# A change to a kernel

A Trainium2 kernel in raw Bass. Each change is traced through the code before it is run; then its result is given, and at the end why.

## The inputs

From the reference program:

~~~python
kernel_name = 'mk_adj_resnorm_d2_adj_r2_372e08'
_drawn_inputs = setup_inputs
def setup_inputs(seed: int=0):
    np.random.seed(seed)
    _w = jnp.asarray
    def _rec_inputs():
        import jax
        import jax.numpy as jnp
        _gk = jax.random.key(seed)
        x = -0.0004776 + 1.001 * jax.random.normal(jax.random.fold_in(_gk, 1), (1354, 512), jnp.float32)
        _a = jax.random.bernoulli(jax.random.fold_in(_gk, 2), 0.0118168, (1354, 1354))
        _a = jnp.logical_or(_a, jnp.eye(1354, dtype=bool))
        _af = _a.astype(jnp.float32)
        adj = _af
        return (x, adj)
    x, adj = _rec_inputs()
    def _L0_gnn_setup():
        import jax, jax.numpy as jnp
        import numpy as np
        N, H, E, HEADS = (1500, 512, 10000, 8)
        DK = H // HEADS
        key = jax.random.key(seed)
        k1, k2, k3, k4 = jax.random.split(key, 4)
        inst_feature = jax.random.normal(k1, (N, H), dtype=jnp.float32)
        rel_pair_index = jax.random.randint(k2, (E, 2), 0, N, dtype=jnp.int64)
        agg = jnp.zeros((N, N), dtype=jnp.float32)
        agg = agg.at[rel_pair_index[:, 0], rel_pair_index[:, 1]].set(1.0)
        agg = agg.at[jnp.arange(N), jnp.arange(N)].set(1.0)
        std = float(np.sqrt(2.0 / (H + DK)))
        Wq = jax.random.normal(k3, (H, H), dtype=jnp.float32) * std
        Wk = jax.random.normal(k4, (H, H), dtype=jnp.float32) * std
        bq = jnp.zeros((H,), dtype=jnp.float32)
        bk = jnp.zeros((H,), dtype=jnp.float32)
        return {'inst_feature': inst_feature, 'aggregator_matrix': agg, 'rel_pair_index': rel_pair_index, 'Wq': Wq, 'bq': bq, 'Wk': Wk, 'bk': bk}
    _L0_gnn_all = _L0_gnn_setup()
    _L0_gnn_in = {k: v for k, v in _L0_gnn_all.items() if k in ('rel_pair_index', 'Wq', 'bq', 'Wk', 'bk')}
    del _L0_gnn_all
    def _L1_gnn_setup():
        import jax, jax.numpy as jnp
        import numpy as np
        N = 4096
        D = 512
        def adjacent_mat(adj):
            adj = adj + jnp.eye(adj.shape[0], dtype=adj.dtype)
            deg = jnp.sum(adj, axis=1)
            dinv = jnp.where(deg > 0, deg ** (-0.5), 0.0).astype(adj.dtype)
            return dinv[:, None] * adj * dinv[None, :]
        key = jax.random.key(seed)
        k1, k2 = jax.random.split(key)
        x = jax.random.normal(k1, (N, D), dtype=jnp.float32)
        Coefficient2 = 1e-08 * jnp.ones((N, N), dtype=jnp.float32)
        A = jax.random.uniform(k2, (N, N), dtype=jnp.float32)
        return {'x': x, 'Coefficient2': Coefficient2, 'A': A}
    _L1_gnn_all = _L1_gnn_setup()
    _L1_gnn_in = {k: v for k, v in _L1_gnn_all.items() if k in ()}
    del _L1_gnn_all
    return {'x': x, 'adj': adj, 'L0_gnn_rel_pair_index': _L0_gnn_in['rel_pair_index'], 'L0_gnn_Wq': _L0_gnn_in['Wq'], 'L0_gnn_bq': _L0_gnn_in['bq'], 'L0_gnn_Wk': _L0_gnn_in['Wk'], 'L0_gnn_bk': _L0_gnn_in['bk']}
def setup_inputs(seed=0):
    import zlib
    import numpy as np
    out = dict(_drawn_inputs(seed))
    spreads = {'L0_gnn_bq': (0.0, 0.8), 'L0_gnn_bk': (0.0, 0.8)}
    factors = {'L0_gnn_Wq': 4.81, 'L0_gnn_Wk': 4.595}
    for name, (base, spread) in spreads.items():
        noise = np.random.default_rng([zlib.crc32(name.encode()), seed]).standard_normal(out[name].shape)
        drawn = base * np.exp(spread * noise) if base else spread * noise
        out[name] = jnp.asarray(drawn.astype(out[name].dtype))
    for name, factor in factors.items():
        out[name] = (out[name] * factor).astype(out[name].dtype)
    return out
~~~

## The kernel

This version passes the check below. Parts that the changes do not touch are left out, as marked.

~~~python
import concourse.bass as bass
from concourse import mybir
from concourse.alu_op_type import AluOpType as ALU
from contextlib import ExitStack
import numpy as np
ACT = mybir.ActivationFunctionType
AX = mybir.AxisListType
f32, bf16, f16, i32 = mybir.dt.float32, mybir.dt.bfloat16, mybir.dt.float16, mybir.dt.int32
P = 128
N, H = 1354, 512
HEADS = 8
DK = H // HEADS
E = 10000
C = -(-N // P)
NP = C * P
TAIL = N - (C - 1) * P
EC = -(-E // P)
EFULL = E // EC
EREST = E - EFULL * EC
HC = H // P
STAGES = 3
DIAG = 1e-7
EPS = 1e-5
E_ZERO = float(np.exp(-DIAG))
FAR = 1e30
XS, ZS = 2048.0, 64.0
EXPONENT = 0x7F800000
TOP = 127 + 14 + 127
GROUP_A = list(range(0, 6))
GROUP_B = list(range(6, C))
X_LOADS = [(0, 3), (3, 7), (7, C)]
BLOCK = 16
ECP = -(-EC // BLOCK) * BLOCK
HU = H + 3
PARTS = [(0, 6), (6, 9), (9, C)]
AHEAD = list(range(0, 5))
BESIDE = list(range(5, C))
BEFORE_LOOP1B, IN_LOOP2, IN_LOOP3, IN_LOOP4 = 1, 2, 1, 1
ROWS_V = (1, 3, 5)
ROWS_S = tuple(r for r in range(C) if r not in ROWS_V)
SUB, OBJ, USED, SUB1, KEY = range(5)
EX_S, EX_0, EX_D, EX_ONE, EX_FIRST, EX_N = 0, HEADS, 2 * HEADS, 3 * HEADS, 3 * HEADS + 1, 3 * HEADS + 2
class Steps:
    def __init__(self, eng, sem, base=0, by=1):
        self.eng, self.sem, self.base, self.by, self.n = eng, sem, base, by, 0
    def __call__(self, instruction):
        instruction.then_inc(self.sem, self.by)
        self.n += self.by
        self.eng.wait_ge(self.sem, self.base + self.n)
PACK_STEPS, SCORE_STEPS, LOOP2_STEPS, ROW_STEPS, LOOP3_STEPS, SUM_STEPS = 5, 3, 12, 12, 17, 3
LOOP4_STEPS, TOTAL_STEPS = 18, 2
def build(nc, x, adj, adj_t, pairs, wq_t, bq, wk_t, bk, out):
    ctx = ExitStack()
    with ctx:
        ctx.enter_context(nc.allow_non_contiguous_dma(reason="the adjacency's diagonal"))
        def sb(name, shape, dt):
            return ctx.enter_context(nc.sbuf_tensor(name, shape, dt))
        def sem(name):
            return ctx.enter_context(nc.semaphore(name))
        at = sb("at", [P, C, NP], f16)
        bm = sb("bm", [P, C, NP], f16)
        xs = sb("xs", [P, C, H], f32)
        u = sb("u", [P, C, HU], f32)
        terms = sb("terms", [P, 2, C, H], f16)
        work = sb("work", [P, ECP * P], f16)
        stage = sb("stage", [P, STAGES * NP], f32)
        gath = sb("gath", [P, 2, H], f32)
        gath_u = sb("gath_u", [P, HU], f32)
        gath_t = sb("gath_t", [P, 2, HC, P], f32)
        biases = sb("biases", [1, 2, H], f32)
# ... lines 71 to 80 left out
        row_x = words[:, 18 * P + 3 * H:18 * P + 4 * H]
        row_x0 = words[:, 18 * P + 4 * H:18 * P + 5 * H]
        stg = stage[:, :].rearrange("p (s n) -> p s n", s=STAGES)
        w_sb = stage[:, 0:2 * HC * H].rearrange("p (w c n) -> p w c n", w=2, c=HC)
        pair_rows = stage[:, 0:2 * N].rearrange("p (w n) -> p w n", w=2)
        bm_e = stage[:, 2 * N:2 * N + NP // 2].bitcast(f16)
        node_row = stage[:, 2 * N + NP // 2:2 * N + NP].bitcast(f16)
        ident = sb("ident", [P, P], f32)
        ident16 = sb("ident16", [P, P], f16)
        ones = sb("ones", [P, P], f32)
        ones16 = sb("ones16", [P, P], f16)
        above16 = sb("above16", [P, P], f16)
        slot_row = sb("slot_row", [P, P], f16)
        slot_id = sb("slot_id", [P, EC], f32)
        raw = sb("raw", [P, EC, 2], i32)
        pf = sb("pf", [P, EC, 2], f32)
        pg = sb("pg", [P, EC, 2], f32)
        ok = sb("ok", [P, EC], f32)
        ok2 = sb("ok2", [P, EC], f32)
        at_idx = sb("at_idx", [P, EC], i32)
        kept = sb("kept", [P, EC], f32)
        code = sb("code", [P, EC, 3], f16)
        rank = sb("rank", [P, EC], f32)
        onecol = sb("onecol", [P, EC], f32)
        total16 = sb("total16", [P, 1], f16)
        base = sb("base", [P, 2], f32)
        count_i = sb("count_i", [P, 2], i32)
        tiles_i = sb("tiles_i", [P, 1], i32)
        slots = sb("slots", [P, EC, 5], f32)
        scores = sb("scores", [P, EC, HEADS], f32)
        exps = sb("exps", [P, EC, EX_N], f32)
        so = sb("so", [P, 5], f32)
        so_i = sb("so_i", [P, 2], i32)
        other = sb("other", [P, 2], f32)
        ahead = sb("ahead", [P, 1], f32)
        earlier = sb("earlier", [P, 4], f32)
        slot_col = sb("slot_col", [P, P], f32)
        same = sb("same", [P, P], f32)
        same_row = sb("same_row", [P, P], f32)
        same_key = sb("same_key", [P, P], f32)
        s8 = sb("s8", [P, HEADS], f32)
        s_other = sb("s_other", [P, HEADS], f32)
        m8 = sb("m8", [P, HEADS], f32)
        m_new = sb("m_new", [P, HEADS], f32)
        ex = sb("ex", [P, EX_N], f32)
        ex_other = sb("ex_other", [P, EX_N], f32)
        z_sum = sb("z_sum", [P, EX_N], f32)
        zz = sb("zz", [P, HEADS], f32)
        shares = sb("shares", [P, 3, HEADS], f32)
        wcd = sb("wcd", [P, 3], f32)
        coef = sb("coef", [P, 5], f32)
        change = sb("change", [P, EC, 1], f32)
        spot = sb("spot", [P, 3], f32)
        spot_i = sb("spot_i", [P, 1], i32)
        one_z = sb("one_z", [P, C], f32)
        ratio = sb("ratio", [P, C], f32)
        a_ii = sb("a_ii", [P, C], f32)
        row_a = sb("row_a", [P, C], f32)
        col_a = sb("col_a", [P, C], f32)
        squares = sb("squares", [P, 2, C], f32)
        roots = sb("roots", [P, 2, C], f32)
        inverse = sb("inverse", [P, 2, C], f32)
        dinv_x = sb("dinv_x", [P, C], f32)
        dinv_z = sb("dinv_z", [P, C], f32)
        peak = sb("peak", [P, 5], f32)
        peak_i = sb("peak_i", [1, 4], i32)
        scale = sb("scale", [P, 2], f32)
        stats = sb("stats", [P, C, 6], f32)
# ... lines 149 to 154 left out
        ps = ctx.enter_context(nc.psum_tensor("ps", [P, 8, 512], f32))
        u_rows = nc.dram_tensor("u_rows", [N, HU], f32).ap()
        x1_rows = nc.dram_tensor("x1_rows", [N + P, H], f32).ap()
        v_rows = nc.dram_tensor("v_rows", [EC * P, H], f32).ap()
# ... lines 159 to 168 left out
        pool_step = sem("pool_step")
        pool_passed = sem("pool_passed")
        idx_ready = sem("idx_ready")
        kept_in = sem("kept_in")
# ... lines 173 to 192 left out
        u_stored = sem("u_stored")
        nodes_ready = sem("nodes_ready")
        x1_stored = sem("x1_stored")
        l1_step = sem("l1_step")
        score_step = sem("score_step")
        l1_onehot = sem("l1_onehot")
        l1_packed = sem("l1_packed")
        l1_slots = sem("l1_slots")
        idx_taken = sem("idx_taken")
        l1_sub = sem("l1_sub")
        l1_obj = sem("l1_obj")
# ... lines 204 to 238 left out
        l4_x1 = sem("l4_x1")
        l4_x0 = sem("l4_x0")
        l4_bm = sem("l4_bm")
        l4_dz = sem("l4_dz")
        l4_done = sem("l4_done")
# ... lines 244 to 268 left out
        x_rows = x[0:(C - 1) * P, :].rearrange("(c p) d -> p c d", p=P)
        adj_flat = adj_t.rearrange("a b -> (a b)").rearrange("(n o) -> n o", o=1)
        def ax_bank(i):
            return i if i < 8 else i - 3
        def rows_cast(eng, r):
            if r in ROWS_V:
                eng.wait_ge(rows_v, ROWS_V.index(r) + 1)
            else:
                eng.wait_ge(rows_s, ROWS_S.index(r) + 1)
        def loop_tiles(eng):
            eng.wait_ge(tiles_ready, 1)
            return eng.value_load(tiles_i[0:1, 0:1], min_val=1, max_val=EC)
        block = ctx.enter_context(nc.Block())
        @block.sync
        def _(sp):
# ... lines 284 to 292 left out
            for k in range(C):
# ... lines 294 to 296 left out
                rows = P if k < C - 1 else TAIL
                sp.dma_start(stg[0:rows, k % STAGES, 0:N], adj_t[k * P:k * P + rows, :]).then_inc(stage_in[k % STAGES], 16)
            sp.dma_start(a_ii[:, 0:C - 1].rearrange("p (c o) -> p c o", o=1), bass.AP(tensor=adj_t.tensor, offset=0, ap=[[N + 1, P], [P * (N + 1), C - 1], [1, 1]])).then_inc(aii_in, 16)
            sp.dma_start(a_ii[0:TAIL, C - 1:C],
                         bass.AP(tensor=adj_t.tensor, offset=(C - 1) * P * (N + 1), ap=[[N + 1, TAIL], [1, 1]])).then_inc(aii_in, 16)
            sp.dma_start(biases[0:1, 0, :], bq.rearrange("(o n) -> o n", o=1)).then_inc(bias_in, 16)
            sp.dma_start(biases[0:1, 1, :], bk.rearrange("(o n) -> o n", o=1)).then_inc(bias_in, 16)
            for r in range(C):
# ... lines 305 to 310 left out
                rows = P if r < C - 1 else TAIL
                sp.dma_start(stg[0:rows, n % STAGES, 0:N], adj[r * P:r * P + rows, :]).then_inc(stage_in[n % STAGES], 16)
            sp.wait_ge(rows_s, len(ROWS_S))
            sp.wait_ge(rows_v, len(ROWS_V))
            sp.dma_start(w_sb[:, 0, :, :], wq_t.rearrange("(c p) n -> p c n", p=P)).then_inc(w_in, 16)
            sp.dma_start(w_sb[:, 1, :, :], wk_t.rearrange("(c p) n -> p c n", p=P)).then_inc(w_in, 16)
            for m, (lo, hi) in enumerate(PARTS):
# ... lines 318 to 321 left out
                for i in range(lo, hi):
                    rows = P if i < C - 1 else TAIL
                    sp.wait_ge(x1_ready, i + 1)
                    sp.dma_start(x1_rows[i * P:i * P + rows, :], xs[0:rows, i, :]).then_inc(x1_stored, 16)
            tiles = loop_tiles(sp)
            sp.wait_ge(x1_fixed, tiles * 16)
            sp.sem_inc(s_passed, 1)
            sp.wait_ge(xt_lo, C)
            for i in range(C):
                rows = P if i < C - 1 else TAIL
                sp.dma_start(xs[0:rows, i, :], x1_rows[i * P:i * P + rows, :]).then_inc(x1_in, 16)
            for i in range(C):
                rows = P if i < C - 1 else TAIL
                sp.wait_ge(scaled, i + 1)
                sp.dma_start(out[i * P:i * P + rows, :], xs[0:rows, i, :]).then_inc(out_done, 16)
            sp.wait_ge(out_done, 16 * C)
        @block.gpsimd
        def _(pool):
            step = Steps(pool, pool_step)
            for t in (ident, ident16, above16):
                v = 1.0 if t is above16 else 0.0
                pool.memset(t[:, :], v).then_inc(pool_step, 1)
                step.n += 1
            pool.wait_ge(pool_step, step.n)
            for t in (ident, ident16):
                pool.affine_select(out=t[:, :], in_=t[:, :], compare_op=ALU.not_equal, fill=1.0, base=0,
                                   pattern=[[-1, P]], channel_multiplier=1).then_inc(consts, 1)
            pool.affine_select(out=above16[:, :], in_=above16[:, :], compare_op=ALU.is_gt, fill=0.0, base=0,
                               pattern=[[1, P]], channel_multiplier=-1).then_inc(consts, 1)
            imp = dict(allow_small_or_imprecise_dtypes=True)
            pool.iota(slot_row[:, :], pattern=[[1, P]], base=1, channel_multiplier=0, **imp).then_inc(consts, 1)
            pool.iota(slot_id[:, :], pattern=[[P, EC]], base=0, channel_multiplier=1, **imp).then_inc(consts, 1)
            pool.iota(slot_col[:, :], pattern=[[1, P]], base=0, channel_multiplier=0, **imp).then_inc(consts, 1)
            pool.wait_ge(idx_ready, 1)
            for c in range(EC):
                pool.indirect_dma_start(out=kept[:, c:c + 1], out_offset=None, in_=adj_flat,
                                        in_offset=bass.IndirectOffsetOnAxis(ap=at_idx[:, c:c + 1], axis=0)).then_inc(kept_in, 16)
            def pool_wait(signal, value):
                pool.wait_ge(signal, value)
                pool.sem_inc(pool_passed, 1)
            tiles = loop_tiles(pool)
            def take_indices(t, n):
                pool.tensor_copy(so_i[:, :], slots[:, bass.ds(t, 1), 0:2].rearrange("p o f -> p (o f)")).then_inc(idx_taken, 1)
                pool_wait(idx_taken, n)
            def gather_x(w, done):
                pool.indirect_dma_start(out=gath[:, w, :], out_offset=None, in_=x,
                                        in_offset=bass.IndirectOffsetOnAxis(ap=so_i[:, w:w + 1], axis=0)).then_inc(done, 16)
            with pool.Fori(0, tiles) as t:
                pool_wait(l1_slots, t + 1)
                take_indices(t, t + 1)
                gather_x(1, l1_obj)
                gather_x(0, l1_sub)
                pool_wait(l1_tile, t + 2)
            pool.wait_ge(u_stored, 16 * C)
            pool.sem_inc(pool_passed, 1)
            with pool.Fori(0, tiles) as t:
                take_indices(t, tiles + t + 1)
                pool.indirect_dma_start(out=gath_u[:, :], out_offset=None, in_=u_rows,
                                        in_offset=bass.IndirectOffsetOnAxis(ap=so_i[:, 0:1], axis=0)).then_inc(l3_u, 16)
                gather_x(1, l3_obj)
                gather_x(0, l3_sub)
                pool_wait(l3_tile, t + 1)
                pool.dma_start(v_rows[bass.ts(t, P), :], prod).then_inc(v_stored, 16)
                pool_wait(v_stored, t * 16 + 16)
                pool.sem_inc(prod_free, 1)
            pool.iota(node_row, pattern=[[1, NP]], base=0, channel_multiplier=0, **imp).then_inc(nodes_ready, 1)
            pool.wait_ge(x1_stored, 16 * C)
            pool.sem_inc(pool_passed, 1)
            with pool.Fori(0, tiles) as t:
                pool_wait(l4_tile, t + 1)
                take_indices(t, tiles * 2 + t + 1)
                pool.indirect_dma_start(out=row_x0, out_offset=None, in_=x1_rows[0:N, :],
                                        in_offset=bass.IndirectOffsetOnAxis(ap=so_i[:, 0:1], axis=0)).then_inc(l4_x0, 16)
                for w, matrix in ((0, adj), (1, adj_t)):
                    pool.indirect_dma_start(out=pair_rows[:, w, :], out_offset=None, in_=matrix,
                                            in_offset=bass.IndirectOffsetOnAxis(ap=so_i[:, 0:1], axis=0)).then_inc(l4_bm, 16)
                with pool.Fori(0, tiles) as o:
                    pool.dma_start(v_other, v_rows[bass.ts(o, P), :]).then_inc(l4_v, 16)
                    pool_wait(l4_sum, t * tiles + o + 1)
                pool_wait(l4_x0, t * 16 + 16)
                pool_wait(l4_x1, t + 1)
                pool.indirect_dma_start(out=x1_rows, out_offset=bass.IndirectOffsetOnAxis(ap=spot_i[:, 0:1], axis=0),
                                        in_=row_x, in_offset=None).then_inc(x1_fixed, 16)
                pool_wait(x1_fixed, t * 16 + 16)
                pool.sem_inc(row_free, 1)
        @block.scalar
        def _(act):
            act.wait_ge(scale_ready, 1)
            for k in range(C):
                act.activation(terms[:, 0, k, :], xs[:, k, :], ACT.Copy, scale=scale[:, 0:1]).then_inc(x_hi, 1)
                if k % 2 == 0:
                    act.wait_ge(stage_in[k % STAGES], 16 * (k // STAGES + 1))
                    rows = P if k < C - 1 else TAIL
                    if k == C - 1:
                        act.wait_ge(pads, 11)
                    act.activation(at[0:rows, k, 0:N], stg[0:rows, k % STAGES, 0:N], ACT.Copy,
                                   accum_out=col_a[0:rows, k:k + 1]).then_inc(at_even, 1)
            def ax_evacuate(i, bank):
                act.wait_ge(ax_done, i + 1)
                act.activation(u[:, i, 0:H], ps[:, bank, :], ACT.Copy, scale=scale[:, 1:2]).then_inc(ax_out, 1)
            def adj_rows(r):
                n = C + r
                rows = P if r < C - 1 else TAIL
                act.wait_ge(stage_in[n % STAGES], 16 * (n // STAGES + 1))
                act.activation(bm[0:rows, r, 0:N], stg[0:rows, n % STAGES, 0:N], ACT.Copy,
                               accum_out=row_a[0:rows, r:r + 1]).then_inc(rows_s, 1)
            for r in (0, 2, 4):
                adj_rows(r)
            for i in GROUP_A:
                ax_evacuate(i, i)
            def roots_of(m):
                lo, hi = PARTS[m]
                act.wait_ge(var0, m + 1)
                act.activation(roots[:, :, lo:hi], squares[:, :, lo:hi], ACT.Sqrt).then_inc(std0, 1)
            def dense_norm(m):
                act.wait_ge(nmr_ready, m + 1)
                for i in range(*PARTS[m]):
                    act.activation(xs[:, i, :], xs[:, i, :], ACT.Identity, scale=inverse[:, 0, i:i + 1],
                                   bias=nmr[:, i:i + 1]).then_inc(x1_ready, 1)
            def high_terms(m):
                act.wait_ge(x1_ready, PARTS[m][1])
                for i in range(*PARTS[m]):
                    act.activation(terms[:, 0, i, :], xs[:, i, :], ACT.Copy, scale=dinv_x[:, i:i + 1]).then_inc(xt_hi, 1)
# ... lines 445 to 463 left out
            def bx_evacuate(i):
                act.wait_ge(bx_done, i + 1)
                act.activation(u[:, i, 0:H], ps[:, i % 5, :], ACT.Copy).then_inc(bx_out, 1)
# ... lines 467 to 482 left out
            act.activation(warm[:, :], warm[:, :], ACT.Sqrt).then_inc(warmed, 1)
            for i in BESIDE[:-IN_LOOP4]:
                bx_evacuate(i)
            with act.Fori(0, tiles) as t:
                act.wait_ge(l4_var, t + 1)
                act.activation(coef[:, 4:5], coef[:, 3:4], ACT.Sqrt, bias=eps_c[:, 0:1]).then_inc(l4_root, 1)
                with act.If(t < 1):
                    for i in BESIDE[-IN_LOOP4:]:
                        bx_evacuate(i)
            for i in range(C):
# ... lines 493 to 498 left out
        def _(pe):
            def together_step(k, first, last, bank_free, ready, matrix, done, chunks=GROUP_A):
                ready(k)
                for i in chunks:
                    if first:
                        bank_free(i)
                    for s in range(2):
                        m = pe.matmul(ps[:, i, :], matrix[:, k, i * P:(i + 1) * P], terms[:, s, k, :],
                                      start=first and s == 0, stop=last and s == 1)
                    if last:
                        m.then_inc(done, 1)
            def in_turn(first, last, bank_free, bank_of, matrix, done):
                def one_chunk(i):
                    bank_free(i)
                    for k in range(C):
                        for s in range(2):
                            m = pe.matmul(ps[:, bass.ds(bank_of(i), 1), :].rearrange("p o d -> p (o d)"),
                                          matrix[:, k, bass.ts(i, P)], terms[:, s, k, :],
                                          start=(k == 0 and s == 0), stop=(k == C - 1 and s == 1))
                    m.then_inc(done, 1)
                if last - first == 1:
                    one_chunk(first)
                else:
                    with pe.Fori(first, last) as i:
                        one_chunk(i)
            pe.wait_ge(consts, 6)
            pe.wait_ge(peak_found, 1)
            pe.transpose(ps[0:1, 7, 0:P], peak[:, 0:1], ident[:, :]).then_inc(peak_row, 1)
            pe.wait_ge(pads, 11)
            pe.wait_ge(scale_found, 1)
            pe.matmul(ps[:, 7, P:P + 2], ones[0:1, :], peak_i[0:1, 2:4].bitcast(f32), start=True, stop=True).then_inc(scale_row, 1)
            for k in range(C):
                pe.wait_ge(at_odd if k % 2 else at_even, k // 2 + 1)
                together_step(k, k == 0, k == C - 1, lambda i: None, lambda k: pe.wait_ge(x_lo, k + 1), at, ax_done)
            in_turn(6, 8, lambda i: None, lambda i: i, at, ax_done)
            in_turn(8, C, lambda i: pe.wait_ge(ax_out, i - 2), lambda i: i - 3, at, ax_done)
            pe.wait_ge(ax_out, 5)
            def bx_step(k):
                together_step(k, k == 0, k == C - 1, lambda i: None, lambda k: pe.wait_ge(xt_lo, k + 1), bm, bx_done, AHEAD)
            def bx_chunks(first, n):
                for i in BESIDE[first:first + n]:
                    in_turn(i, i + 1, lambda i: pe.wait_ge(bx_out, i - 4), lambda i: i % 5, bm, bx_done)
            for k in range(0, 7):
                pe.wait_ge(bm_ready, k + 1)
                bx_step(k)
            pe.wait_ge(base_in, 1)
            pe.wait_ge(ax_out, C)
            pe.matmul(ps[:, 5, 0:1], above16[:, :], total16[:, :], start=True, stop=True)
            pe.matmul(ps[:, 5, 1:2], ones16[:, :], total16[:, :], start=True, stop=True).then_inc(base_done, 1)
            pe.wait_ge(bm_ready, C)
            for k in range(7, C):
                bx_step(k)
            tiles = loop_tiles(pe)
            with pe.Fori(0, tiles) as t:
                for c in range(EC):
                    if c % BLOCK == 0:
                        pe.wait_ge(l1_onehot, t * (ECP // BLOCK) + c // BLOCK + 1)
                    m = pe.matmul(ps[:, 7, 0:3], onehot[:, c // BLOCK, :, c % BLOCK], code[:, c, :], start=(c == 0), stop=(c == EC - 1))
                m.then_inc(l1_packed, 1)
            pe.wait_ge(w_in, 32)
            pe.wait_ge(bias_in, 32)
            bx_chunks(0, BEFORE_LOOP1B)
            with pe.Fori(0, tiles) as t:
                pe.wait_ge(l1_tile, t + 1)
                for w, got in ((1, l1_obj), (0, l1_sub)):
                    pe.wait_ge(got, 16 * t + 16)
                    for c in range(HC):
                        m = pe.transpose(ps[:, 5 if w else 7, c * P:(c + 1) * P], gath[:, w, c * P:(c + 1) * P], ident[:, :])
                    m.then_inc(l1_turned, 1)
                for n, (w, done) in enumerate(((1, l1_k), (0, l1_q))):
                    pe.matmul(ps[:, 5 + w, :], ones[0:1, :], biases[0:1, w, :], start=True, stop=False)
                    pe.wait_ge(l1_turned_sb, 2 * t + 1 + n)
                    for c in range(HC):
                        m = pe.matmul(ps[:, 5 + w, :], gath_t[:, w, c, :], w_sb[:, w, c, :], start=False, stop=(c == HC - 1))
                    m.then_inc(done, 1)
            with pe.Fori(0, tiles) as t:
                with pe.Fori(0, tiles) as o:
                    pe.wait_ge(id_diag, t * tiles + o + 1)
                    pe.matmul(ps[:, 7, 0:2 * P], ones[:, :], words[:, 8 * P:10 * P], start=True, stop=True).then_inc(id_row, 1)
                    pe.wait_ge(s_diag, t * tiles + o + 1)
                    for g in range(2):
                        m = pe.matmul(ps[:, 5 + g, :], ones[:, :], words[:, g * 512:(g + 1) * 512], start=True, stop=True)
                    m.then_inc(s_row, 1)
                with pe.If(t < 1):
                    bx_chunks(BEFORE_LOOP1B, IN_LOOP2)
            with pe.Fori(0, tiles) as t:
                pe.wait_ge(l3_diag, t + 1)
                pe.matmul(ps[:, 7, 0:P], ones[:, :], diag[:, 8, :], start=True, stop=True).then_inc(l3_row, 1)
                with pe.Fori(0, tiles) as o:
                    pe.wait_ge(l3_same, t * tiles + o + 1)
                    pe.matmul(ps[:, 6, 0:EX_N], same[:, :], ex_other[:, :], start=True, stop=True).then_inc(l3_sum, 1)
                with pe.If(t < 1):
                    bx_chunks(BEFORE_LOOP1B + IN_LOOP2, IN_LOOP3)
            placed = BEFORE_LOOP1B + IN_LOOP2 + IN_LOOP3
            bx_chunks(placed, len(BESIDE) - placed - IN_LOOP4)
            def change_product(c, done, added, before):
                if c >= 2:
                    pe.wait_ge(added, before + c - 1)
                for s in range(2):
                    m = pe.matmul(ps[:, 6 + c % 2, :], bm_e[:, c * P:(c + 1) * P], dz[:, s, :], start=(s == 0), stop=(s == 1))
                m.then_inc(done, 1)
            with pe.Fori(0, tiles) as t:
                with pe.If(t > 0):
                    pe.wait_ge(l4_dz, t + 1)
                    for c in range(C):
                        change_product(c, l4_done, l4_added, t * C)
                pe.wait_ge(l4_diag, t + 1)
                pe.matmul(ps[:, 7, 0:P], ones[:, :], diag[:, 8, :], start=True, stop=True).then_inc(l4_row, 1)
                with pe.Fori(0, tiles) as o:
                    pe.wait_ge(l4_v, (t * tiles + o) * 16 + 16)
                    pe.wait_ge(l4_same, t * tiles + o + 1)
                    pe.matmul(ps[:, 6, :], same[:, :], v_other, start=True, stop=True).then_inc(l4_sum, 1)
                with pe.If(t < 1):
                    bx_chunks(len(BESIDE) - IN_LOOP4, IN_LOOP4)
            pe.wait_ge(l4_dz, tiles + 1)
            change_product(0, last_done, last_added, 0)
            change_product(1, last_done, last_added, 0)
            pe.wait_ge(bx_out, C)
            for k in range(C):
                if k + 2 < C:
                    change_product(k + 2, last_done, last_added, 0)
                together_step(k, k == 0, k == C - 1, lambda i: None, lambda k: pe.wait_ge(zt_lo, k + 1), at, y_done)
            pe.wait_ge(last_added, C)
            in_turn(6, 8, lambda i: None, lambda i: i, at, y_done)
            in_turn(8, C, lambda i: pe.wait_ge(y_added, i - 7), lambda i: i - 8, at, y_done)
        @block.vector
        def _(dve):
# ... lines 626 to 632 left out
            dve.memset(at[:, C - 1, :], 0.0).then_inc(pads, 1)
            dve.memset(at[:, 0:C - 1, N:NP], 0.0).then_inc(pads, 1)
            dve.memset(bm[:, C - 1, :], 0.0).then_inc(pads, 1)
            dve.memset(bm[:, 0:C - 1, N:NP], 0.0).then_inc(pads, 1)
            dve.memset(ones[:, :], 1.0).then_inc(pads, 1)
            dve.sem_inc(prod_free, 1)
            dve.sem_inc(row_free, 1)
            dve.sem_inc(l1_tile, 1)
            dve.sem_inc(l4_dz, 1)
            dve.sem_inc(l4_done, C)
            dve.sem_inc(l4_added, C)
            main(dve.memset(ones16[:, :], 1.0))
            main(dve.memset(onecol[:, :], 1.0))
# ... lines 646 to 668 left out
            main(dve.tensor_reduce(peak[0:1, 4:5], ps[0:1, 7, 0:P], AX.X, ALU.max))
            main(dve.tensor_scalar(peak_i[:, 0:1], peak[0:1, 4:5].bitcast(i32), EXPONENT, None, ALU.bitwise_and))
            main(dve.tensor_scalar(peak_i[:, 1:2], peak_i[:, 0:1], float(32 << 23), None, ALU.max))
            main(dve.tensor_scalar(peak_i[:, 2:3], peak_i[:, 1:2], -1.0, float(TOP << 23), ALU.mult, ALU.add))
# ... lines 673 to 687 left out
            def dense_finish(m):
                lo, hi = PARTS[m]
                dve.wait_ge(std0, m + 1)
                main(dve.reciprocal(inverse[:, :, lo:hi], roots[:, :, lo:hi]))
                dve.tensor_scalar(dinv_x[:, lo:hi], inverse[:, 1, lo:hi], XS, None, ALU.mult).then_inc(v_step, 1)
                dve.tensor_scalar(dinv_z[:, lo:hi], inverse[:, 1, lo:hi], 0.5 * ZS / XS, None, ALU.mult).then_inc(v_step, 1)
                dve.scalar_tensor_tensor(nmr[:, lo:hi], mv[:, lo:hi, 0], -1.0, inverse[:, 0, lo:hi], ALU.mult, ALU.mult).then_inc(v_step, 1)
                dve.tensor_scalar(u[:, lo:hi, H + 2], inverse[:, 1, lo:hi], XS, None, ALU.mult).then_inc(v_step, 1)
                main.n += 4
                dve.wait_ge(v_step, main.n)
                dve.sem_inc(nmr_ready, 1)
                dve.sem_inc(counts_ready, 1)
            def low_term(i):
                dve.wait_ge(xt_hi, i + 1)
                dve.scalar_tensor_tensor(terms[:, 1, i, :], xs[:, i, :], dinv_x[:, i:i + 1], terms[:, 0, i, :],
                                         ALU.mult, ALU.subtract).then_inc(xt_lo, 1)
            def two_way(first, last):
                for r in range(first, last):
                    if r in ROWS_V:
                        n = C + r
                        dve.wait_ge(stage_in[n % STAGES], 16 * (n // STAGES + 1))
                        dve.tensor_scalar(bm[:, r, 0:N], stg[:, n % STAGES, 0:N], 1.0, 0.0, ALU.mult, ALU.add,
                                          accum_out=row_a[:, r:r + 1]).then_inc(rows_v, 1)
                    rows_cast(dve, r)
                    main(dve.tensor_tensor(bm[:, r, :], bm[:, r, :], at[:, r, :], ALU.add))
                    dve.scalar_tensor_tensor(bm[:, r, r * P:(r + 1) * P], ident16[:, :], 2.0, bm[:, r, r * P:(r + 1) * P],
                                             ALU.mult, ALU.add).then_inc(bm_ready, 1)
# ... lines 715 to 742 left out
            def low_terms(first, last):
                for i in range(first, last):
                    low_term(i)
# ... lines 746 to 761 left out
            dve.wait_ge(base_done, 1)
            main(dve.tensor_copy(base[:, :], ps[:, 5, 0:2]))
            main(dve.scalar_tensor_tensor(rank[:, :], rank[:, :], base[:, 0:1], ok[:, :], ALU.add, ALU.mult))
            main(dve.tensor_scalar(count_i[:, 0:1], base[:, 1:2], 1.0, float(P - 1), ALU.max, ALU.add))
            dve.tensor_scalar(tiles_i[:, :], count_i[:, 0:1], 7, None, ALU.logical_shift_right).then_inc(tiles_ready, 1)
            tiles = loop_tiles(dve)
            def held(t, table):
                return table[:, bass.ds(t, 1), :].rearrange("p o f -> p (o f)")
            def spread(columns, n):
                return columns.rearrange("p (h o) -> p h o", o=1).to_broadcast([P, n, P])
            def eyes(n):
                return ident[:, :].rearrange("p (o s) -> p o s", o=1).to_broadcast([P, n, P])
            with dve.Fori(0, tiles) as t:
# ... lines 775 to 785 left out
                step(dve.tensor_scalar(so[:, SUB1:SUB1 + 1], so[:, SUB:SUB + 1], so[:, USED:USED + 1], -1.0, ALU.add, ALU.add))
                dve.tensor_copy(held(t, slots), so[:, :]).then_inc(l1_slots, 1)
                step(dve.tensor_scalar(rank[:, :], rank[:, :], -float(P), None, ALU.add))
                assert step.n == PACK_STEPS, step.n
                dve.wait_ge(l1_slots, t + 1)
            with dve.Fori(0, tiles) as t:
                step = Steps(dve, score_step, t * SCORE_STEPS)
                step(dve.tensor_copy(so[:, :], held(t, slots)))
                dve.wait_ge(l1_q, t + 1)
                dve.wait_ge(l1_k_sb, t + 1)
# ... lines 796 to 801 left out
            with dve.Fori(0, tiles) as t:
                step = Steps(dve, l2_step, t * LOOP2_STEPS)
                dve.tensor_copy(so[:, :], held(t, slots)).then_inc(l2_step, 1)
                dve.tensor_copy(s8[:, :], held(t, scores)).then_inc(l2_step, 1)
                dve.memset(m8[:, :], DIAG).then_inc(l2_step, 1)
                dve.memset(earlier[:, :], 0.0).then_inc(l2_step, 1)
                step.n = 4
                step(dve.tensor_copy(ahead[:, :], slot_id[:, bass.ds(t, 1)]))
                dve.sem_inc(v_passed, 1)
                with dve.Fori(0, tiles) as o:
                    turn = t * tiles + o
                    one = Steps(dve, row_step, turn * ROW_STEPS)
                    dve.tensor_copy(s_other[:, :], held(o, scores)).then_inc(row_step, 1)
                    one.n += 1
                    one(dve.tensor_copy(other[:, :], held(o, slots)[:, SUB1:KEY + 1]))
                    dve.tensor_tensor(diag[:, 8:10, :], eyes(2), spread(other[:, :], 2), ALU.mult).then_inc(id_diag, 1)
                    dve.tensor_tensor(diag[:, 0:HEADS, :], eyes(HEADS), spread(s_other[:, :], HEADS), ALU.mult).then_inc(s_diag, 1)
# ... lines 819 to 822 left out
                    dve.tensor_scalar(same[:, :], same_row[:, :], -1.0, FAR, ALU.add, ALU.mult).then_inc(row_step, 1)
                    dve.wait_ge(row_step, one.base + one.n)
                    one.n += 1
                    dve.scalar_tensor_tensor(same_row[:, :], slot_col[:, :], ahead[:, :], same_row[:, :], ALU.is_lt, ALU.mult,
# ... lines 827 to 842 left out
                step(dve.tensor_scalar(ex[:, EX_D:EX_D + HEADS], m8[:, :], -1.0, DIAG, ALU.mult, ALU.add))
                dve.sem_inc(l2_arg, 1)
                step(dve.tensor_scalar(ex[:, EX_ONE:EX_ONE + 1], earlier[:, 1:2], 0.0, so[:, USED:USED + 1], ALU.is_equal, ALU.mult))
                step(dve.tensor_scalar(ex[:, EX_FIRST:EX_FIRST + 1], earlier[:, 0:1], 0.0, so[:, USED:USED + 1], ALU.is_equal, ALU.mult))
# ... lines 847 to 850 left out
            with dve.Fori(0, tiles) as t:
                step = Steps(dve, l3_step, t * LOOP3_STEPS)
                step(dve.tensor_copy(so[:, :], held(t, slots)))
                dve.tensor_scalar(diag[:, 8, :], ident[:, :], so[:, SUB1:SUB1 + 1], None, ALU.mult).then_inc(l3_diag, 1)
                dve.memset(z_sum[:, :], 0.0).then_inc(l3_step, 1)
                step.n += 1
                step(dve.tensor_copy(ex[:, :], held(t, exps)))
                dve.wait_ge(l3_row, t + 1)
                dve.sem_inc(v_passed, 1)
                with dve.Fori(0, tiles) as o:
                    turn = t * tiles + o
                    one = Steps(dve, sum_step, turn * SUM_STEPS)
                    dve.tensor_copy(ex_other[:, :], held(o, exps)).then_inc(sum_step, 1)
                    one.n += 1
                    one(dve.tensor_copy(other[:, 0:1], held(o, slots)[:, SUB1:SUB1 + 1]))
                    dve.tensor_scalar(same[:, :], ps[:, 7, 0:P], other[:, 0:1], None, ALU.is_equal).then_inc(l3_same, 1)
                    dve.wait_ge(l3_sum, turn + 1)
# ... lines 868 to 891 left out
            with dve.Fori(0, tiles) as t:
                with dve.If(t > 0):
                    dve.wait_ge(bx_out, C)
                    for c in range(C):
                        dve.wait_ge(l4_done, C * t + c + 1)
                        dve.tensor_tensor(u[:, c, 0:H], u[:, c, 0:H], ps[:, 6 + c % 2, :], ALU.add).then_inc(l4_added, 1)
                    dve.wait_ge(l4_added, C * t + C)
                    dve.sem_inc(v_passed, 1)
                dve.sem_inc(l4_tile, 1)
                step = Steps(dve, l4_step, t * LOOP4_STEPS)
                step(dve.tensor_copy(so[:, :], held(t, slots)))
                dve.tensor_scalar(diag[:, 8, :], ident[:, :], so[:, SUB1:SUB1 + 1], None, ALU.mult).then_inc(l4_diag, 1)
                dve.wait_ge(row_free, t + 1)
# ... lines 905 to 911 left out
                step(dve.tensor_copy(spot_i[:, :], spot[:, 2:3]))
                dve.wait_ge(nodes_ready, 1)
                step(dve.tensor_scalar(bm_e[:, :], node_row, so[:, SUB:SUB + 1], 2.0, ALU.is_equal, ALU.mult))
                dve.wait_ge(l4_bm, t * 32 + 32)
                step(dve.tensor_tensor(pair_rows[:, 0, :], pair_rows[:, 0, :], pair_rows[:, 1, :], ALU.add))
                step(dve.tensor_tensor(bm_e[:, 0:N], bm_e[:, 0:N], pair_rows[:, 0, :], ALU.add))
                dve.wait_ge(l4_row, t + 1)
                dve.sem_inc(v_passed, 1)
                with dve.Fori(0, tiles) as o:
                    turn = t * tiles + o
                    one = Steps(dve, total_step, turn * TOTAL_STEPS)
                    one(dve.tensor_copy(other[:, 0:1], held(o, slots)[:, SUB1:SUB1 + 1]))
                    dve.tensor_scalar(same[:, :], ps[:, 7, 0:P], other[:, 0:1], None, ALU.is_equal).then_inc(l4_same, 1)
                    dve.wait_ge(l4_sum, turn + 1)
                    one(dve.tensor_tensor(row_x, row_x, ps[:, 6, :], ALU.subtract))
                    assert one.n == TOTAL_STEPS, one.n
                dve.sem_inc(v_passed, 1)
                step(dve.bn_stats(stats[:, 0, :], row_x))
                dve.sem_inc(v_passed, 1)
                step(dve.bn_aggr(coef[:, 2:4], stats[:, 0, :]))
                dve.sem_inc(l4_var, 1)
                dve.wait_ge(l4_root, t + 1)
                step(dve.reciprocal(coef[:, 1:2], coef[:, 4:5]))
                step(dve.tensor_scalar(row_x, row_x, coef[:, 2:3], coef[:, 1:2], ALU.subtract, ALU.mult))
                dve.sem_inc(l4_x1, 1)
                dve.wait_ge(l4_x0, t * 16 + 16)
                step(dve.tensor_tensor(row_x0, row_x, row_x0, ALU.subtract))
                step(dve.tensor_scalar(dz[:, 0, :], row_x0, coef[:, 0:1], None, ALU.mult))
                step(dve.scalar_tensor_tensor(dz[:, 1, :], row_x0, coef[:, 0:1], dz[:, 0, :], ALU.mult, ALU.subtract))
                dve.sem_inc(l4_dz, 1)
                assert step.n == LOOP4_STEPS, step.n
            for i in range(C + 1):
# ... lines 944 to 964 left out
def kernel(x, adj, L0_gnn_rel_pair_index, L0_gnn_Wq, L0_gnn_bq, L0_gnn_Wk, L0_gnn_bk):
# ... lines 966 to 968 left out
    laid_out = {
        "x": np.ascontiguousarray(x),
        "adj": np.ascontiguousarray(adj),
        "adj_t": np.ascontiguousarray(np.asarray(adj).T),
        "pairs": np.ascontiguousarray(L0_gnn_rel_pair_index),
        "wq_t": np.ascontiguousarray(np.asarray(L0_gnn_Wq).T),
# ... lines 975 to 979 left out
    args = [nc.dram_tensor(f"in_{k}", a.shape, mybir.dt.from_np(a.dtype), kind="ExternalInput").ap() for k, a in laid_out.items()]
    out = nc.dram_tensor("out", (N, H), f32, kind="ExternalOutput").ap()
# ... lines 982 to 985 left out
~~~

## The check

Each version is built for the chip and then run in the instruction-level simulator with its race detector on. The run must end, and the outputs must be finite and agree with the reference within bounds. A version can fail by a data race, a semaphore race, a deadlock, NaN or inf, wrong values, a read of memory that it has not written, or a refusal by the build. The simulator fills memory that was never written with NaN and refuses most reads of bytes that still belong to an earlier tile.

## Change 1, to the kernel above

~~~diff
--- before.py
+++ after.py
@@ -35,7 +35,8 @@
 PARTS = [(0, 6), (6, 9), (9, C)]
 AHEAD = list(range(0, 5))
 BESIDE = list(range(5, C))
-BEFORE_LOOP1B, IN_LOOP2, IN_LOOP3, IN_LOOP4 = 1, 2, 1, 1
+STEPS_TO_RANKS, STEPS_TO_PACK = 6, 9
+BEFORE_QK, AFTER_QK, IN_LOOP2, IN_LOOP3, IN_LOOP4 = 1, 1, 1, 1, 1
 ROWS_V = (1, 3, 5)
 ROWS_S = tuple(r for r in range(C) if r not in ROWS_V)
 SUB, OBJ, USED, SUB1, KEY = range(5)
@@ -111,6 +112,7 @@
         exps = sb("exps", [P, EC, EX_N], f32)
         so = sb("so", [P, 5], f32)
         so_i = sb("so_i", [P, 2], i32)
+        row_i = sb("row_i", [P, 2], i32)
         other = sb("other", [P, 2], f32)
         ahead = sb("ahead", [P, 1], f32)
         earlier = sb("earlier", [P, 4], f32)
@@ -360,8 +362,8 @@
                 pool.wait_ge(signal, value)
                 pool.sem_inc(pool_passed, 1)
             tiles = loop_tiles(pool)
-            def take_indices(t, n):
-                pool.tensor_copy(so_i[:, :], slots[:, bass.ds(t, 1), 0:2].rearrange("p o f -> p (o f)")).then_inc(idx_taken, 1)
+            def take_indices(t, n, into=so_i):
+                pool.tensor_copy(into[:, :], slots[:, bass.ds(t, 1), 0:2].rearrange("p o f -> p (o f)")).then_inc(idx_taken, 1)
                 pool_wait(idx_taken, n)
             def gather_x(w, done):
                 pool.indirect_dma_start(out=gath[:, w, :], out_offset=None, in_=x,
@@ -372,10 +374,17 @@
                 gather_x(1, l1_obj)
                 gather_x(0, l1_sub)
                 pool_wait(l1_tile, t + 2)
+            def gather_rows():
+                for dst, matrix, done in ((row_x0, x1_rows[0:N, :], l4_x0), (pair_rows[:, 0, :], adj, l4_bm), (pair_rows[:, 1, :], adj_t, l4_bm)):
+                    pool.indirect_dma_start(out=dst, out_offset=None, in_=matrix,
+                                            in_offset=bass.IndirectOffsetOnAxis(ap=row_i[:, 0:1], axis=0)).then_inc(done, 16)
+            pool.iota(node_row, pattern=[[1, NP]], base=0, channel_multiplier=0, **imp).then_inc(nodes_ready, 1)
+            pool.wait_ge(x1_stored, 16 * C)
             pool.wait_ge(u_stored, 16 * C)
-            pool.sem_inc(pool_passed, 1)
+            take_indices(0, tiles + 1, row_i)
+            gather_rows()
             with pool.Fori(0, tiles) as t:
-                take_indices(t, tiles + t + 1)
+                take_indices(t, tiles + t + 2)
                 pool.indirect_dma_start(out=gath_u[:, :], out_offset=None, in_=u_rows,
                                         in_offset=bass.IndirectOffsetOnAxis(ap=so_i[:, 0:1], axis=0)).then_inc(l3_u, 16)
                 gather_x(1, l3_obj)
@@ -384,17 +393,11 @@
                 pool.dma_start(v_rows[bass.ts(t, P), :], prod).then_inc(v_stored, 16)
                 pool_wait(v_stored, t * 16 + 16)
                 pool.sem_inc(prod_free, 1)
-            pool.iota(node_row, pattern=[[1, NP]], base=0, channel_multiplier=0, **imp).then_inc(nodes_ready, 1)
-            pool.wait_ge(x1_stored, 16 * C)
-            pool.sem_inc(pool_passed, 1)
             with pool.Fori(0, tiles) as t:
                 pool_wait(l4_tile, t + 1)
-                take_indices(t, tiles * 2 + t + 1)
-                pool.indirect_dma_start(out=row_x0, out_offset=None, in_=x1_rows[0:N, :],
-                                        in_offset=bass.IndirectOffsetOnAxis(ap=so_i[:, 0:1], axis=0)).then_inc(l4_x0, 16)
-                for w, matrix in ((0, adj), (1, adj_t)):
-                    pool.indirect_dma_start(out=pair_rows[:, w, :], out_offset=None, in_=matrix,
-                                            in_offset=bass.IndirectOffsetOnAxis(ap=so_i[:, 0:1], axis=0)).then_inc(l4_bm, 16)
+                with pool.If(t > 0):
+                    take_indices(t, tiles * 2 + t + 1, row_i)
+                    gather_rows()
                 with pool.Fori(0, tiles) as o:
                     pool.dma_start(v_other, v_rows[bass.ts(o, P), :]).then_inc(l4_v, 16)
                     pool_wait(l4_sum, t * tiles + o + 1)
@@ -538,7 +541,7 @@
             def bx_chunks(first, n):
                 for i in BESIDE[first:first + n]:
                     in_turn(i, i + 1, lambda i: pe.wait_ge(bx_out, i - 4), lambda i: i % 5, bm, bx_done)
-            for k in range(0, 7):
+            for k in range(0, STEPS_TO_RANKS):
                 pe.wait_ge(bm_ready, k + 1)
                 bx_step(k)
             pe.wait_ge(base_in, 1)
@@ -546,7 +549,7 @@
             pe.matmul(ps[:, 5, 0:1], above16[:, :], total16[:, :], start=True, stop=True)
             pe.matmul(ps[:, 5, 1:2], ones16[:, :], total16[:, :], start=True, stop=True).then_inc(base_done, 1)
             pe.wait_ge(bm_ready, C)
-            for k in range(7, C):
+            for k in range(STEPS_TO_RANKS, STEPS_TO_PACK):
                 bx_step(k)
             tiles = loop_tiles(pe)
             with pe.Fori(0, tiles) as t:
@@ -557,7 +560,9 @@
                 m.then_inc(l1_packed, 1)
             pe.wait_ge(w_in, 32)
             pe.wait_ge(bias_in, 32)
-            bx_chunks(0, BEFORE_LOOP1B)
+            for k in range(STEPS_TO_PACK, C):
+                bx_step(k)
+            bx_chunks(0, BEFORE_QK)
             with pe.Fori(0, tiles) as t:
                 pe.wait_ge(l1_tile, t + 1)
                 for w, got in ((1, l1_obj), (0, l1_sub)):
@@ -571,6 +576,7 @@
                     for c in range(HC):
                         m = pe.matmul(ps[:, 5 + w, :], gath_t[:, w, c, :], w_sb[:, w, c, :], start=False, stop=(c == HC - 1))
                     m.then_inc(done, 1)
+            bx_chunks(BEFORE_QK, AFTER_QK)
             with pe.Fori(0, tiles) as t:
                 with pe.Fori(0, tiles) as o:
                     pe.wait_ge(id_diag, t * tiles + o + 1)
@@ -580,7 +586,7 @@
                         m = pe.matmul(ps[:, 5 + g, :], ones[:, :], words[:, g * 512:(g + 1) * 512], start=True, stop=True)
                     m.then_inc(s_row, 1)
                 with pe.If(t < 1):
-                    bx_chunks(BEFORE_LOOP1B, IN_LOOP2)
+                    bx_chunks(BEFORE_QK + AFTER_QK, IN_LOOP2)
             with pe.Fori(0, tiles) as t:
                 pe.wait_ge(l3_diag, t + 1)
                 pe.matmul(ps[:, 7, 0:P], ones[:, :], diag[:, 8, :], start=True, stop=True).then_inc(l3_row, 1)
@@ -588,8 +594,8 @@
                     pe.wait_ge(l3_same, t * tiles + o + 1)
                     pe.matmul(ps[:, 6, 0:EX_N], same[:, :], ex_other[:, :], start=True, stop=True).then_inc(l3_sum, 1)
                 with pe.If(t < 1):
-                    bx_chunks(BEFORE_LOOP1B + IN_LOOP2, IN_LOOP3)
-            placed = BEFORE_LOOP1B + IN_LOOP2 + IN_LOOP3
+                    bx_chunks(BEFORE_QK + AFTER_QK + IN_LOOP2, IN_LOOP3)
+            placed = BEFORE_QK + AFTER_QK + IN_LOOP2 + IN_LOOP3
             bx_chunks(placed, len(BESIDE) - placed - IN_LOOP4)
             def change_product(c, done, added, before):
                 if c >= 2:
~~~

### Trace

1. The hunks in order.
   - Constants: `STEPS_TO_RANKS, STEPS_TO_PACK = 6, 9`. The chunk split becomes 1, 1, 1, 1, 1.
   - New tile `row_i`, [P, 2] i32.
   - `take_indices` gains `into`.
   - New `gather_rows`. The iota of `node_row` and the wait on `x1_stored` move in front of pool's loop 3, with the first gathers into `row_x0` and `pair_rows` (`l4_x0`, `l4_bm`). Loop 3 counts `idx_taken` one higher.
   - Loop 4 gathers only under `pool.If(t > 0)`.
   - PE: `bx_step` splits 0..5, 6..8, 9..10, the last of these after the pack loop.
   - PE: chunk 6 moves between loop 1b and loop 2. The offsets of later chunks follow.

2. Sizes: C = 11, NP = 1408, EC = 79, HC = 4. `row_i` adds 8 bytes per partition. The printed big tiles come to about 200 KB against roughly 213 KB usable, so the growth is small. Pool's copy f32 to i32 into `row_i` has the same form as into `so_i`, and SBUF operands are legal there.

3. `idx_taken` values. Loop 1 makes 1..tiles. The new call makes tiles+1, and waits for it. Loop 3 at t=0 waits tiles+2, at its last trip 2·tiles+1. Loop 4 at t=1 makes 2·tiles+2 and waits `tiles * 2 + t + 1` = 2·tiles+2; at its last trip 3·tiles. With tiles = 1 the If body never runs. Every count matches.

4. `l4_x0` and `l4_bm`: the early gather gives 16 and 32. The DVE waits at t=0 are `t * 16 + 16` = 16 and `t * 32 + 32` = 32. At t=1 the If body brings them to 32 and 64. Pool has passed `pool_wait(l4_x0, t * 16 + 16)` before, and DVE has passed the wait on `l4_bm` before `l4_x1`, so increments of two tiles cannot mix.

5. Can `row_i` be overwritten under a gather that still reads its indices? The next write is in trip 1 of loop 4. Pool has then waited on `l4_x0` itself, and on `l4_x1`, which DVE raises after waiting for both `l4_bm` gathers. Loop 3 rewrites only `so_i`. The separate tile keeps the pending gathers' indices intact.

6. `pair_rows` is `stage[:, 0:2708]`, `bm_e` is 2708..3412, `node_row` is 3412..4116. `w_sb` is `stage[:, 0:4096]`, so the moved writes land on the weights. Are PE's reads over? Pool leaves loop 1 after `pool_wait(l1_tile, t + 2)`, at the last trip tiles+1. One increment is the initial one; the rest come from trips of loop 1b, in lines left out. PE itself waits `l1_tile` ≥ t+1 before it transposes into bank 5, where q of the last trip lay, so the increment must follow DVE's `dve.wait_ge(l1_q, t + 1)` and its read of q. `l1_q` rides on the last matmul from `w_sb`, and the Trainium skill (TensorE) states that matmuls complete in program order. The weights are finished with when the iota and the gathers start.

7. After that point, does anything else touch `stage`? Printed loops 2 and 3 use `words`, `diag`, `same`, `gath`, `gath_u` and `prod`. DVE writes `bm_e` only in loop 4, after `nodes_ready`. `pair_rows` is first read after `l4_bm` there. No conflict shows.

8. `row_x0` is `words[:, 4352:4864]`, inside `work` (5120 f32 wide). The onehot matmuls read `work` in the pack loop, all before loop 1b, so step 6's order covers them. In loop 2 PE reads `words` 0..1280. The old code wrote `row_x0` only after `l4_tile`; is that wait now missed? The views `prod` and `v_other` are defined in left-out lines 71 to 80. From 18P upward there are five H-wide blocks of which `row_x` and `row_x0` are the fourth and fifth, and the printed code names `row_x0` only in loop 4. This cannot be settled fully from the page, but nothing printed writes there in loop 3.

9. The values gathered early: x1_rows is changed only by the scatter in loop 4, after the wait on `l4_x0`. At t=0 the old gather also saw unfixed rows. The stores are complete because of `pool.wait_ge(x1_stored, 16 * C)`, which the Trainium skill (DMA) requires before a dependent DMA. `slots` of tile 0 is ordered by `l1_slots`.

10. Can the earlier `x1_stored` wait hang? Pool leaves loop 1 only after PE's loop 1b, which follows `bx_step(10)`. That needs `xt_lo` ≥ 11, hence `xt_hi` 11, hence `x1_ready` 11. SP's stores need only `x1_ready` and its own earlier waits; `u_stored` was already awaited in this place. No printed path leads back to loop 3. One `pool_passed` increment before loop 3 and the one before loop 4 are gone; no printed line waits on that semaphore.

11. PE bx steps: banks 0..4 hold open groups across the pack matmuls, which use bank 7, and the base matmuls, which use bank 5. `start` clears bits per bank, so the open sums survive. Step 6 now comes after `bm_ready` ≥ 11, stronger than before. Steps 0..5, 6..8, 9..10 cover each k once, so `bx_done` reaches 5.

12. Does delaying `bx_done` past the pack loop close a cycle? The pack loop waits only on `l1_onehot`, whose single running count t·5 + block + 1 fits one producer, DVE. ACT's evacuation of chunks 0..4 is in left-out lines, and it gates chunk 5 (`bx_out` ≥ 1) before loop 1b as before. `w_in` and `bias_in` depend on SP loads, those of `w_in` issued after the row casts, not on `bx_done`.

13. Chunk 6 now waits `bx_out` ≥ 2 before loop 2, rather than after its first inner loop. If ACT evacuated chunk 1 only after its own loop 2, PE, DVE and ACT would lock. The printed tail has ACT evacuate `BESIDE[:-IN_LOOP4]` after `warm`; the AHEAD evacuations lie in lines 467 to 482. Chunk 0 is known to be evacuated independently of loop 1b, and since all five AHEAD chunks finish together at k=10, taking them together there is the natural reading. It stays a residual risk.

14. Chunk totals: 1+1+1+1 placed, one more, one in loop 4, six in all: chunks 5..10 in order, `bx_out` waits 1..6. Chunk 10 still waits for chunk 5's evacuation, which precedes ACT's loop 4.

15. Weighing: all counts agree and the prefetch reads final rows. The riskiest new access is the write of `pair_rows` and `node_row` over `w_sb`, closed by `pool_wait(l1_tile, t + 2)`. Left over are the unseen `words` views and ACT's placement of the AHEAD evacuations. The forecast is a pass, with a deadlock at chunk 6 as the main alternative.

Verdict before the run: it passes the check (chance of passing: 77 in 100).

### Result

The version passed the check.

## Why change 1 passed

A near version failed with a data race:

~~~text
RaceCondition: Single-core race (core 0)
WRITE(so_i) without proper synchronization with prior op READ(so_i) that updates l4_bm to 32, but this WRITE only waited on l4_bm >= 0.
Prior Instruction I-504 :  PL DMACopy out=[dt.float32@stage_set+1354:[[4224, 128], [1, 1354]]] in=[dt.float32@in_adj_t_set:[[1354, 1354], [1, 1354]], dt.int32@so_i_set:[[2, 128], [1, 1]], R[Pool_last_index_502]] queue=qPoolDynamic mode=Copy oob_is_err=True cce_op=AluOpType.bypass single_packet=False ant_dge_precooked=False  update:S[l4_bm]+=16
Current Instruction I-510 :  PL TensorCopy out=[dt.int32@so_i_set:[[2, 128], [1, 2]]] in=[dt.float32@slots_set:R[Pool_tmp_515][[395, 128], [1, 2]]]  update:S[idx_taken]++1
~~~

From that version to this one:

~~~diff
--- before.py
+++ after.py
@@ -113,4 +113,5 @@
         so = sb("so", [P, 5], f32)
         so_i = sb("so_i", [P, 2], i32)
+        row_i = sb("row_i", [P, 2], i32)
         other = sb("other", [P, 2], f32)
         ahead = sb("ahead", [P, 1], f32)
@@ -362,6 +363,6 @@
                 pool.sem_inc(pool_passed, 1)
             tiles = loop_tiles(pool)
-            def take_indices(t, n):
-                pool.tensor_copy(so_i[:, :], slots[:, bass.ds(t, 1), 0:2].rearrange("p o f -> p (o f)")).then_inc(idx_taken, 1)
+            def take_indices(t, n, into=so_i):
+                pool.tensor_copy(into[:, :], slots[:, bass.ds(t, 1), 0:2].rearrange("p o f -> p (o f)")).then_inc(idx_taken, 1)
                 pool_wait(idx_taken, n)
             def gather_x(w, done):
@@ -377,9 +378,9 @@
                 for dst, matrix, done in ((row_x0, x1_rows[0:N, :], l4_x0), (pair_rows[:, 0, :], adj, l4_bm), (pair_rows[:, 1, :], adj_t, l4_bm)):
                     pool.indirect_dma_start(out=dst, out_offset=None, in_=matrix,
-                                            in_offset=bass.IndirectOffsetOnAxis(ap=so_i[:, 0:1], axis=0)).then_inc(done, 16)
+                                            in_offset=bass.IndirectOffsetOnAxis(ap=row_i[:, 0:1], axis=0)).then_inc(done, 16)
             pool.iota(node_row, pattern=[[1, NP]], base=0, channel_multiplier=0, **imp).then_inc(nodes_ready, 1)
             pool.wait_ge(x1_stored, 16 * C)
             pool.wait_ge(u_stored, 16 * C)
-            take_indices(0, tiles + 1)
+            take_indices(0, tiles + 1, row_i)
             gather_rows()
             with pool.Fori(0, tiles) as t:
@@ -395,6 +396,6 @@
             with pool.Fori(0, tiles) as t:
                 pool_wait(l4_tile, t + 1)
-                take_indices(t, tiles * 2 + t + 2)
                 with pool.If(t > 0):
+                    take_indices(t, tiles * 2 + t + 1, row_i)
                     gather_rows()
                 with pool.Fori(0, tiles) as o:
~~~

The easiest place to break was the index tile of the hoisted gathers. `gather_rows()` issues three indirect DMAs before Pool's loop 3, and nothing on Pool awaits them before that loop's first `take_indices`.

In the near version they read `so_i`, which that copy rewrites. The message pairs I-504, the `adj_t` gather that brings `l4_bm` to 32, with I-510, a TensorCopy into `so_i` that "only waited on l4_bm >= 0". I-510 is likely the first copy of loop 3. The rule comes from the message: a compute write needs a wait or an explicit drain that covers the completion of the DMA that still reads those bytes.

Here `take_indices(0, tiles + 1, row_i)` and `ap=row_i[:, 0:1]` give the gathers their own indices, while loop 3 writes only `so_i`. `row_i` is next written in trip 1 of loop 4. By then Pool has passed `pool_wait(l4_x0, t * 16 + 16)` and `pool_wait(l4_x1, t + 1)`. DVE raises `l4_x1` only after `dve.wait_ge(l4_bm, t * 32 + 32)`, so all three gathers are complete.

The early destinations in `stage`, `pair_rows` and `node_row`, overlay `w_sb`; `row_x0` lies in `words`. `pool_wait(l1_tile, t + 2)` at the end of loop 1 holds them back, though the matching increment in loop 1b is not printed.

The trace in hindsight. The forecast was right. Step 5 decided it: the separate tile and the waits on `l4_x0` and `l4_x1` are the real protection. Step 15 nevertheless ranks the overlay of `w_sb` as the riskiest access.

Steps 6, 8, 12 and 13 rested partly on left-out lines: the `l1_tile` increment, the `words` and `onehot` views, and ACT's evacuation of chunks 0..4. The pass settles in the simulator that chunk 6's wait `bx_out` ≥ 2 before loop 2 does not lock, and that no race is reported on `row_x0` or on the `stage` overlays. It leaves the chip unsettled.

To carry over. When indirect gathers are hoisted above a loop that reloads its own indices, check which tile holds their indices and that its next write comes after a wait covering every one of those gathers' completions.
